# A change to a kernel

A Trainium2 kernel in raw Bass. Each change is traced through the code before it is run; then its result is given, and at the end why.

## The inputs

From the reference program:

~~~python
kernel_name = 'mk_early_fusion_d1_tok_img1024_r4_37cdb2'
~~~

The reference program's inputs, by name, type and shape:

~~~text
x: float32 [4, 5, 128, 128]
txt: float32 [4, 512, 256]
L0_tok_W: float32 [320, 256]
L0_tok_gamma: float32 [256]
L0_attn_norm_w: float32 [256]
L0_attn_Wq: float32 [256, 1024]
L0_attn_Wkv: float32 [256, 2048]
L0_attn_Wout: float32 [1024, 256]
L0_attn_Wg: float32 [256, 16]
L0_ffn_gate_w: float32 [256, 8]
L0_ffn_w1: float32 [8, 256, 1024]
L0_ffn_w2: float32 [8, 1024, 256]
~~~

## The kernel

This version passes the check below. Parts that the changes do not touch are left out, as marked.

~~~python
from contextlib import ExitStack
import concourse.bass as bass
from concourse import mybir
F32 = mybir.dt.float32
F32R = mybir.dt.float32r
F16 = mybir.dt.float16
BF16 = mybir.dt.bfloat16
U32 = mybir.dt.uint32
ALU = mybir.AluOpType
ACT = mybir.ActivationFunctionType
AX = mybir.AxisListType
ds = bass.ds
P = 128
PATCH = 8
# ... lines 15 to 45 left out
def fusion_block_kernel(nc, x, txt, tok_W, tok_gamma, norm_w, Wq, Wkv, Wout, Wg, gate_w, w1, w2, out):
    B, C_IN, IMG, _ = x.shape
    _, N_TXT, D = txt.shape
    GRID = IMG // PATCH
    N_IMG = GRID * GRID
    N = N_IMG + N_TXT
    NT = N // P
    NTI = N_IMG // P
    DC = D // P
    INNER = Wq.shape[1]
    HEADS = Wg.shape[1]
    DH = INNER // HEADS
    PAIRS = HEADS // 2
    COUPLES = PAIRS // 2
    E, _, HID = w1.shape
    HC = HID // P
    CAP = int(2.0 * N / E)
    SLOTS = B * CAP
    ST = SLOTS // P
    HALF = 384
    TH = HALF // P
    ROWS = C_IN * PATCH
    SHIFTS = 3
    TAPS = -(-PATCH // SHIFTS)
    VCOLS = INNER + HEADS
    V_PIECES = [(t, h0, 5, 0) for t in range(NT) for h0 in (0, 5)] + [(t, 10, 6, HEADS) for t in range(NT)]
    NV, V_EARLY, V_INNER = len(V_PIECES), 2 * NT, 6
    SCALE = float(DH) ** -0.5
    assert (N, SLOTS, DC, NT, DH) == (2 * HALF, 2 * HALF, 2, 6, 64)
    x2_dram = nc.dram_tensor("ffn_rows", (B * N, D), F32, kind="Internal").ap()
    p_dram = nc.dram_tensor("router_probs", (B * E, N), F32, kind="Internal").ap()
    picks_dram = nc.dram_tensor("picked_tokens", (B * E, 2, CAP), F32, kind="Internal").ap()
    out_rows = out.rearrange("b n d -> (b n) d")
    top = ExitStack()
    with top:
        def sem(name):
            return top.enter_context(nc.semaphore(name))
        const_in = sem("const_in")
        qk_w_in = sem("qk_w_in")
        v_w_in = sem("v_w_in")
        o_w_in = sem("o_w_in")
        v_w_cut = sem("v_w_cut")
# ... lines 88 to 93 stand in the diff
        h_copied = sem("h_copied")
        pair_w = sem("pair_w")
        tok_full = sem("tok_full")
# ... lines 97 to 99 left out
        ln2 = sem("ln2")
# ... lines 101 to 127 left out
        at_hi = sem("at_hi")
        at_lo = sem("at_lo")
        op_full = sem("op_full")
# ... lines 131 to 136 stand in the diff
        soft = sem("soft")
        logit_exp = sem("logit_exp")
        probs_ready = sem("probs_ready")
# ... lines 140 to 165 left out
        def is_last_couple(c):
            return isinstance(c, int) and c == COUPLES - 1
        def wait_apart(eng, s, value):
            eng.wait_ge(s, value)
            eng.sem_inc(fence, 1)
# ... lines 171 to 173 left out
        RING32 = 3
        LN_STEPS = 11
# ... lines 176 to 181 stand in the diff
            def sb_small(name, shape, dt):
                return small.enter_context(nc.sbuf_tensor(name, shape, dt))
# ... lines 184 to 187 left out
            wq_raw = sb("wq_raw", [P, DC, INNER], F32)
            wk_raw = sb("wk_raw", [P, DC, INNER], F32)
            stage = sb("stage", [P, DC * VCOLS], F32)
            wv = [sb(f"wv_{s}", [P, DC, VCOLS], F32R) for s in ("hi", "lo")]
            wo = [sb(f"wo_{s}", [P, PAIRS, D], F32R) for s in ("hi", "lo")]
            wp = [[sb(f"wp{u}_{s}", [P, 2, DC, P], F32R) for s in ("hi", "lo")] for u in range(2)]
            tok_w = sb("tok_w", [P, TAPS, D], F32)
            gamma = sb("gamma", [P, D], F32)
            nw = sb("nw", [P, DC], F32)
            gw = sb("gw", [P, DC, E], F32)
# ... lines 198 to 200 left out
            img = sb("img", [P, GRID, IMG], F32)
            h = sb("h", [P, NT, D], F32)
            xn = sb("xn", [P, NT, D], F32)
            xT = [sb(f"xT_{s}", [P, DC, N], F32R) for s in ("hi", "lo")]
            cut = [[sb(f"cut_{w}_{s}", [P, N], F16) for s in ("hi", "lo")] for w in "qk"]
            key_both = sb("key_both", [P, 2, 2, N], F16)
            key_max = sb("key_max", [P, 2, 2, N], F16)
            query_both = sb("query_both", [P, 2, 2, N], F16)
            query_max = sb("query_max", [P, 2, 2, N], F16)
# ... lines 210 to 215 left out
            aT = [sb(f"aT_{s}", [P, 2, N], F32R) for s in ("hi", "lo")]
# ... lines 217 to 225 left out
            pT = sb("pT", [E, N], F32)
            h_next = stage[:, 0:NT * D].rearrange("p (t d) -> p t d", t=NT)
            x2T = img[:].rearrange("p a b -> p (a b)")[:, 0:DC * N].rearrange("p (c n) -> p c n", c=DC)
# ... lines 229 to 235 left out
            tr_b = ps("tr_b", [P, 512])
            o_v = o_b[:, 0:NT * (DH + 1)].rearrange("p (t d) -> p t d", t=NT)
# ... lines 238 to 261 stand in the diff
                        hi, lo = cut[which]
                        done = spread_q if which == 0 else spread_k
                        for hd in range(2):
# ... lines 265 to 269 left out
                            for dst, src in moves:
                                sp.dma_start(dst, src[half, :]).then_inc(done, 16)
                    def max_row(n, u, hd):
                        sp.wait_ge(mt_copied, 2 * n + hd + 1)
                        sp.dma_start(query_max[64:65, u, hd, :], m_row[:, hd, :]).then_inc(spread_m[hd], 16)
                    def pair_step(n, u):
                        sp.wait_ge(st_full, 12 * n)
# ... lines 277 to 280 left out
                    def batch(b, more):
                        with sp.Fori(0, COUPLES - 1) as c:
                            pair_step(PAIRS * b + 2 * c, 0)
                            pair_step(PAIRS * b + 2 * c + 1, 1)
                        n = PAIRS * b + PAIRS - 1
                        pair_step(n - 1, 0)
                        max_row(n, 1, 1)
                        if more:
                            sp.wait_ge(st_full, 12 * n)
                            spread(0, n + 1, 0)
                            spread(1, n + 1, 0)
                        sp.wait_ge(op_added, 3 * COUPLES * (b + 1))
                        dst = out_rows[ds(b * N, N), :].rearrange("(t p) d -> p t d", p=P)
# ... lines 294 to 302 stand in the diff
                    with sp.Fori(0, B - 1) as b:
                        batch(b, True)
# ... lines 305 to 310 stand in the diff
                    pool.memset(ident_b[:], 0.0)
                    pool.memset(mask_q[:], 0.0)
# ... lines 313 to 322 left out
                    def split_pair(n, p, u):
                        wait_apart(pool, pj_free, 4 * n + PJ_CREDIT - 4)
                        cols = ds(p * P, P)
# ... lines 326 to 331 left out
                    def split_pairs(b, first_couple, couples):
                        with pool.Fori(first_couple, couples) as c:
                            for u in range(2):
# ... lines 335 to 348 stand in the diff
                            load_text(pool, b + 1, h_next, txt_in)
                        store_probs(b - 1)
                        split_pairs(b, 2, COUPLES)
# ... lines 352 to 357 left out
                    pool.wait_ge(v_w_cut, 2)
                    pool.dma_start(stage[:, 0:PAIRS * D].rearrange("p (k n) -> p k n", k=PAIRS),
                                   Wout.rearrange("(k p) n -> p k n", p=P)).then_inc(o_w_in, 16)
                    split_pairs(0, 1, COUPLES)
                    next_image(0)
                    pool.wait_ge(o_w_cut, 2)
                    load_text(pool, 1, h_next, txt_in)
# ... lines 365 to 370 stand in the diff
                    def three_terms(dst, lhs, rhs, first, last):
                        terms = [(0, 0), (1, 0), (0, 1)]
                        for i, (a, c) in enumerate(terms):
                            mm = pe.matmul(dst, lhs[a], rhs[c], start=first and i == 0, stop=last and i == 2)
                        return mm
                    def project(which, half, n, u):
                        pe.wait_ge(pj_free, 4 * n + 2 * which + half + 1 + PJ_CREDIT - 2)
                        for c in range(DC):
                            mm = three_terms(
                                pj_b[:, half, 0:HALF],
                                [w[:, which, c, :] for w in wp[u]],
                                [t[:, c, HALF * half:HALF * half + HALF] for t in xT],
                                c == 0, c == DC - 1)
                        mm.then_inc(pj_full, 1)
                    def max_piece(n, u, hd, i):
                        pe.wait_ge(mx_free, 12 * n + 6 * hd + i + 1)
                        at = 0
                        for q, k0, w, _ in MAX_PIECES[i]:
                            dst = mx_b[:, i % 2, at:at + w]
                            diag = k0 <= q * P < k0 + w
                            mm = pe.matmul(dst, query_both[:, u, hd, q * P:q * P + P],
# ... lines 392 to 401 left out
                    def score_piece(n, u, hd, i):
                        pe.wait_ge(st_free, 12 * n + 6 * hd + i + 1)
                        at = 0
                        for j, q0, w in SCORE_PIECES[i]:
                            dst = st_b[:, i % 2, at:at + w]
                            ks = slice(j * P, j * P + P)
                            diag = q0 == j * P
                            pe.matmul(dst, key_both[:, u, hd, ks], query_both[:, u, hd, q0:q0 + w],
                                      start=True, stop=False)
                            mm = pe.matmul(dst, key_max[0:65, u, hd, ks], query_max[0:65, u, hd, q0:q0 + w],
# ... lines 412 to 417 left out
                    def weigh_values(n, hd, head, tiles):
# ... lines 419 to 421 left out
                        for q in tiles:
                            for j in range(q + 1):
                                ps_ = slice(PROB_AT[j, q], PROB_AT[j, q] + P)
                                first, last = j == 0, j == q
                                pe.matmul(o_v[:, q, 0:DH + 1], p_hi[:, hd, ps_], v_hi[:, j, ds(head, 1), :],
                                          start=first, stop=False)
                                pe.matmul(o_v[:, q, 0:DH], p_hi[:, hd, ps_], v_lo[:, j, ds(head, 1), :],
                                          start=False, stop=False)
                                mm = pe.matmul(o_v[:, q, 0:DH + 1], p_lo[:, hd, ps_], v_hi[:, j, ds(head, 1), :],
# ... lines 431 to 441 left out
                    def project_out(c, couple, k):
# ... lines 443 to 447 left out
                        for t in range(2):
                            tok = slice((2 * k + t) * P, (2 * k + t) * P + P)
                            for u in range(2):
                                mm = three_terms(pj_b[:, k % 2, D * t:D * t + D],
                                                 [a[:, u, tok] for a in aT],
                                                 [w[:, ds(2 * c + u, 1), :] for w in wo],
                                                 u == 0, u == 1)
                        mm.then_inc(op_full, 1)
                    def project_tokens(b, t, arrived, count):
                        pe.wait_ge(arrived, count)
                        for k in range(TAPS):
                            rows = ROWS * min(SHIFTS, PATCH - SHIFTS * k)
                            gr = GRID // NTI
                            lhs = img[0:rows, gr * t:gr * t + gr, SHIFTS * k:IMG:PATCH]
                            mm = pe.matmul(pj_b[:, t, 0:D], lhs, tok_w[0:rows, k, :],
                                           start=k == 0, stop=k == TAPS - 1)
                        mm.then_inc(tok_full, 1)
                    def turn_x(b, i):
# ... lines 466 to 469 left out
                        for t in range(TH):
                            mm = pe.transpose(pj_b[:, half, t * P:t * P + P],
                                              xn[:, TH * half + t, c * P:c * P + P], ident[:])
                        mm.then_inc(xt_full, 1)
                    def first_head(b, c, u, first, more, router):
                        p = 2 * c + u
                        n = PAIRS * b + p
# ... lines 477 to 480 left out
                        couple = COUPLES * b + c - 1
                        if first:
                            pe.wait_ge(v_lo_done, NV * (b + 1))
                        max_piece(n, u, 1, 0)
                        max_piece(n, u, 1, 1)
                        if turn:
                            turn_x(b + 1, 0)
# ... lines 488 to 498 stand in the diff
                        if front:
                            pe.wait_ge(pj_free, PJ_CREDIT + 4 * (n + 2))
                            pe.wait_ge(op_added, 3 * couple)
                            project_tokens(b + 1, 0, img_in, 16 * IMG_DMAS * (b + 1))
# ... lines 503 to 507 left out
                            project_out(c - 1, couple, 0)
                        max_piece(n, u, 1, 3)
# ... lines 510 to 523 stand in the diff
                        if front:
                            project_tokens(b + 1, 1, img_in, 16 * IMG_DMAS * (b + 1))
                        if out_now:
# ... lines 527 to 540 left out
                    def second_head(b, c, u, first, more, router):
                        p = 2 * c + u
                        n = PAIRS * b + p
# ... lines 544 to 576 left out
                        if ahead:
                            done = 3 * (COUPLES * b + c)
                            project_next(to, par, 0, done if u == 1 or is_first_couple(c) else done - 3)
# ... lines 580 to 588 left out
                        if ahead:
                            project(0, 1, to, par)
# ... lines 591 to 599 left out
                        if ahead:
                            project(1, 0, to, par)
# ... lines 602 to 604 left out
                        if ahead:
                            project(1, 1, to, par)
# ... lines 607 to 609 left out
                    def project_next(n, u, half, added):
                        pe.wait_ge(pair_w, 4 * n + 4)
                        pe.wait_ge(op_added, added)
                        project(0, half, n, u)
# ... lines 614 to 618 left out
                    def finish(b, more):
                        n = PAIRS * b + PAIRS - 1
# ... lines 621 to 630 left out
                        if more:
                            for i in range(V_INNER + 4, V_EARLY):
                                value_piece(b + 1, i)
                        pe.wait_ge(pj_free, PJ_CREDIT + 4 * (n + (2 if more else 1)))
                        for k in range(NT // 2):
                            project_out(COUPLES - 1, COUPLES * b + COUPLES - 1, k)
                    def value_piece(b, i):
                        if i == 0:
                            pe.wait_ge(xt_lo, 4 * (b + 1))
                            pe.wait_ge(v_w_cut, 2)
                            pe.wait_ge(mx_free, 2 + 12 * PAIRS * b)
                        if i == V_INNER:
                            pe.wait_ge(st_free, 2 + 12 * PAIRS * b)
                        if i == V_EARLY + 2:
                            pe.wait_ge(mx_free, 2 + 12 * PAIRS * b + 6)
                        before = [j for j in range(i) if v_bank[j] == v_bank[i]]
                        if before:
                            pe.wait_ge(v_lo_done, NV * b + before[-1] + 1)
                        t, h0, nh, ng = V_PIECES[i]
                        w = nh * DH + ng
                        for c in range(DC):
                            mm = three_terms(four[v_bank[i]][:, 0:w],
                                             [a[:, c, t * P:t * P + P] for a in xT],
                                             [a[:, c, h0 * DH:h0 * DH + w] for a in wv],
                                             c == 0, c == DC - 1)
                        mm.then_inc(v_full, 1)
                    def first_maxima(b):
                        pe.wait_ge(v_lo_done, NV * b + V_EARLY)
                        pe.wait_ge(spread_q, SPREAD * (PAIRS * b + 1))
# ... lines 660 to 665 stand in the diff
                    def turn_x2(b, i):
                        c, half = i // 2, i % 2
                        if i == 0:
                            pe.wait_ge(x2_ready, b + 1)
# ... lines 670 to 672 left out
                        for t in range(TH):
                            mm = pe.transpose(o_b[:, t * P:t * P + P], xn[:, TH * half + t, c * P:c * P + P], ident[:])
                        mm.then_inc(x2t_full, 1)
                    def logits(b):
                        pe.wait_ge(x2t_copied, 4 * (b + 1))
                        for t in range(NT):
                            for c in range(DC):
                                mm = pe.matmul(o_b[:, t * E:t * E + E], x2T[:, c, t * P:t * P + P], gw[:, c, :],
                                               start=c == 0, stop=c == DC - 1)
# ... lines 682 to 688 left out
                    def batch(b, more):
                        with pe.Fori(1, COUPLES - 1) as c:
                            couple_step(b, c, more)
                        couple_step(b, COUPLES - 1, more)
                        finish(b, more)
                        if more:
                            first_maxima(b + 1)
# ... lines 696 to 703 stand in the diff
                                turn_x2(b, i)
                            logits(b)
# ... lines 706 to 714 stand in the diff
                    project_next(0, 0, 0, 0)
                    project(0, 1, 0, 0)
                    project(1, 0, 0, 0)
                    project(1, 1, 0, 0)
                    for i in range(V_EARLY):
                        value_piece(0, i)
                    first_maxima(0)
# ... lines 722 to 727 stand in the diff
                    batch(B - 1, False)
                @block.scalar
                def _(act):
                    def split_projection(which, half, n):
                        if half == 0:
                            act.wait_ge(spread_q if which == 0 else spread_k, SPREAD * n)
                        act.wait_ge(pj_full, 4 * n + 2 * which + half + 1)
                        act.activation(cut[which][0][:, HALF * half:HALF * half + HALF],
                                       pj_b[:, half, 0:HALF], ACT.Copy).then_inc(pj_hi, 1)
# ... lines 737 to 757 left out
                    def root(k, src, dst):
                        act.wait_ge(root_in, k + 1)
                        act.activation(dst, src, ACT.Sqrt).then_inc(root_out, 1)
# ... lines 761 to 765 left out
                    def first_head(b, c, u, first, more, router):
                        n = PAIRS * b + 2 * c + u
                        front = is_last_couple(c) and u == 0 and more
                        turn = is_last_couple(c) and u == 1 and more
                        if turn:
# ... lines 771 to 790 stand in the diff
                        max_row(n, 1)
                        exponentials(n, 0, 4)
# ... lines 793 to 799 left out
                    def second_head(b, c, u, first, more, router):
                        n = PAIRS * b + 2 * c + u
                        before = COUPLES * b + c - (1 if u == 0 else 0)
# ... lines 803 to 817 left out
                        if ahead:
                            split_projection(0, 0, to)
# ... lines 820 to 824 left out
                        if ahead:
                            split_projection(0, 1, to)
# ... lines 827 to 831 left out
                        if ahead:
                            split_projection(1, 0, to)
                            split_projection(1, 1, to)
# ... lines 835 to 845 left out
                    def value_piece(b, i):
                        t, h0, nh, ng = V_PIECES[i]
                        act.wait_ge(v_full, NV * b + i + 1)
                        if ng:
                            act.activation(gate[:, t, :], four[v_bank[i]][:, nh * DH:nh * DH + ng], ACT.Exp, scale=-1.0)
                        act.activation(v_hi[:, t, h0:h0 + nh, 0:DH],
                                       four[v_bank[i]][:, 0:nh * DH].rearrange("p (h d) -> p h d", d=DH),
                                       ACT.Copy).then_inc(v_hi_done, 1)
                    def batch(b, more):
                        with act.Fori(1, COUPLES - 1) as c:
                            couple_step(b, c, more)
                        couple_step(b, COUPLES - 1, more)
                        for half in range(2):
# ... lines 859 to 861 left out
                            turned_outputs(PAIRS * b + PAIRS - 1, 1, COUPLES * b + COUPLES - 1, half)
                        if more:
# ... lines 864 to 871 stand in the diff
                            couple_step(b + 1, 0, True, True)
                        else:
# ... lines 874 to 880 left out
                                       ACT.Copy).then_inc(x2t_copied, 1)
                    def exp_logits(b):
# ... lines 883 to 897 stand in the diff
                        turned_x(0, i)
                    for which in range(2):
                        for half in range(2):
                            split_projection(which, half, 0)
# ... lines 902 to 907 stand in the diff
                    batch(B - 1, False)
                @block.vector
                def _(dve):
                    def split_projection(which, half, n):
                        dve.wait_ge(pj_hi, 4 * n + 2 * which + half + 1)
                        cols = slice(HALF * half, HALF * half + HALF)
                        dve.tensor_tensor(cut[which][1][:, cols], pj_b[:, half, 0:HALF], cut[which][0][:, cols],
                                          ALU.subtract).then_inc(pj_free, 1)
# ... lines 916 to 933 left out
                    def normalise(n, hd, head):
                        k = 2 * n + hd
                        dve.wait_ge(pv_done, PV_CREDIT + k + 1)
                        dve.tensor_tensor(den[:, 0, :], o_v[:, :, DH], gate[:, :, ds(head, 1)].rearrange("p t a -> p (t a)"),
# ... lines 938 to 974 left out
                        dve.wait_ge(root_out, 2 * b + 1)
                        dve.reciprocal(rt[:, 2, 0:NTI], rt[:, 1, 0:NTI]).then_inc(ln, 1)
# ... lines 977 to 983 stand in the diff
                            s = dve.tensor_scalar(xn[:, t, :], pj_b[:, t, 0:D], mv[:, t, 0:1], rt[:, 2, t:t + 1],
                                                  ALU.subtract, ALU.mult)
                        chain(s, 4, ln, LN_STEPS * b)
                        for t in range(NTI):
                            s = dve.tensor_tensor(to[:, t, :], xn[:, t, :], gamma[:], ALU.mult)
                        s.then_inc(ln, 1)
                    def moments(b, src, arrived, count):
                        dve.wait_ge(arrived, count)
                        dve.wait_ge(ln, LN_STEPS * b + 5)
                        for t in range(NT):
                            s = dve.bn_stats(stats[:, t, :], src[:, t, :])
# ... lines 995 to 1003 left out
                    def normed_x(b, src):
# ... lines 1005 to 1011 left out
                        for t in range(NT):
                            s = dve.tensor_scalar(xn[:, t, :], src[:, t, :], mv[:, t, 0:1], rt[:, 3, t:t + 1],
# ... lines 1014 to 1022 left out
                    def first_head(b, c, u, first, more, router):
                        p = 2 * c + u
                        n = PAIRS * b + p
# ... lines 1026 to 1028 left out
                        couple = COUPLES * b + c - 1
# ... lines 1030 to 1032 left out
                            normed_x2(b - 1, True)
                        if not first:
                            normalise(n - 1, 0, 2 * p - 2)
# ... lines 1036 to 1059 stand in the diff
                            token_moments(b + 1)
                        low_part(n, 0, 3)
                        if front:
# ... lines 1063 to 1067 left out
                    def second_head(b, c, u, first, more, router):
                        p = 2 * c + u
                        n = PAIRS * b + p
# ... lines 1071 to 1099 left out
                        if ahead:
                            split_projection(0, 0, to)
# ... lines 1102 to 1108 left out
                        if ahead:
                            split_projection(0, 1, to)
# ... lines 1111 to 1121 left out
                        if ahead:
                            split_projection(1, 0, to)
                            split_projection(1, 1, to)
# ... lines 1125 to 1135 left out
                    def value_piece(b, i):
                        t, h0, nh, ng = V_PIECES[i]
                        dve.wait_ge(v_hi_done, NV * b + i + 1)
                        dve.tensor_tensor(v_lo[:, t, h0:h0 + nh, :],
                                          four[v_bank[i]][:, 0:nh * DH].rearrange("p (h d) -> p h d", d=DH),
                                          v_hi[:, t, h0:h0 + nh, 0:DH], ALU.subtract).then_inc(v_lo_done, 1)
                        if i == NV - 1:
                            dve.tensor_scalar(gate[:], gate[:], 1.0, None, ALU.add).then_inc(gate_ready, 1)
                    def finish(b, more):
                        n = PAIRS * b + PAIRS - 1
# ... lines 1146 to 1152 left out
                        if more:
                            for i in range(V_INNER + 4, V_EARLY):
                                value_piece(b + 1, i)
                        for k in range(NT // 2):
                            add_out(b, COUPLES * b + COUPLES - 1, k)
                    def x2_moments(b, tiles):
                        dve.wait_ge(op_added, 3 * COUPLES * (b + 1))
                        for t in tiles:
                            s = dve.bn_stats(stats[:, t, :], h[:, t, :])
                        if tiles[-1] == NT - 1:
                            s.then_inc(ln2, 1)
# ... lines 1164 to 1168 left out
                        chain(s, 2, ln2, LN2_STEPS * b)
                        dve.tensor_scalar(rt[:, 0, :], mv[:, :, 1], LN_EPS, None, ALU.add).then_inc(root2_in, 1)
                    def normed_x2(b, more):
                        dve.wait_ge(root2_out, b + 1)
                        chain(dve.reciprocal(rt[:, 2, :], rt[:, 1, :]), 3, ln2, LN2_STEPS * b)
                        if more:
                            dve.wait_ge(xt_full, 4 * (b + 2))
                        for t in range(NT):
                            s = dve.tensor_scalar(xn[:, t, :], h[:, t, :], mv[:, t, 0:1], rt[:, 2, t:t + 1],
                                                  ALU.subtract, ALU.mult)
                        s.then_inc(x2_ready, 1)
                    def first_maxima(b):
                        for i in range(NPIECE):
                            max_piece(PAIRS * b, 0, i)
                        join_maxima(PAIRS * b, 0)
# ... lines 1184 to 1201 left out
                    def batch(b, more):
                        with dve.Fori(1, COUPLES - 1) as c:
                            couple_step(b, c, more)
                        couple_step(b, COUPLES - 1, more)
                        finish(b, more)
                        if more:
                            first_maxima(b + 1)
# ... lines 1209 to 1219 stand in the diff
                        else:
                            x2_moments(b, tuple(range(NT)))
# ... lines 1222 to 1230 left out
                    stage_v = stage[:].rearrange("p (c n) -> p c n", c=DC)
                    stage_o = stage[:, 0:PAIRS * D].rearrange("p (k n) -> p k n", k=PAIRS)
                    def split_staged(w, src, arrived, bytes_, done):
                        dve.wait_ge(arrived, bytes_)
# ... lines 1235 to 1241 stand in the diff
                    normed_tokens(0, h)
                    moments(0, h, txt_in_0, 16)
                    variance(0)
                    normed_x(0, h)
                    for i in range(4):
                        turned_x(0, i)
# ... lines 1248 to 1260 stand in the diff
                        batch(b, True)
                    batch(B - 1, False)
# ... lines 1263 to 1265 left out
            with exp:
# ... lines 1267 to 1270 left out
                R = B * E
# ... lines 1272 to 1274 left out
                W1C = DC * HID * 2 // W_CUTS
# ... lines 1276 to 1285 left out
                w1_raw = sbe("w1_raw", [P, DC * HID], F32)
                w2_raw = sbe("w2_raw", [P, HC * D], F32)
                w1s = [[sbe(f"w1_{u}_{s}", [P, DC * HID], F32R) for s in ("hi", "lo")] for u in range(2)]
                w2s = [[sbe(f"w2_{u}_{s}", [P, HC * D], F32R) for s in ("hi", "lo")] for u in range(2)]
                rows = [sbe(f"rows_{u}", [P, ST, D], F32) for u in range(2)]
                gT = [sbe(f"gT_{s}", [P, DC, SLOTS], F32R) for s in ("hi", "lo")]
# ... lines 1292 to 1299 left out
                def load_picks(eng, entries):
                    eng.wait_ge(picks_stored, 16)
                    rows_of = P // B
                    for b in entries:
                        src = picks_dram[E * b:E * b + E].rearrange("e k (p t) -> p (e k) t", t=ST)
                        dst = picks[rows_of * b:rows_of * b + rows_of].rearrange("p e k t -> p (e k) t")
                        eng.dma_start(dst, src).then_inc(picks_in, 16)
                with nc.Block() as block:
                    @block.sync
                    def _(sp):
                        def load_weights(e):
                            sp.wait_ge(w_cut_lo, W_CUTS * e)
                            sp.dma_start(w1_raw[:].rearrange("p (c n) -> p c n", c=DC),
                                         w1[ds(e, 1)].rearrange("a (c p) n -> (a p) c n", p=P)).then_inc(w_raw_in, 16)
# ... lines 1314 to 1320 stand in the diff
                        load_weights(0)
                        sp.wait_ge(pick, PICKED + 2)
                        sp.dma_start(second[:], halves[R:2 * R]).then_inc(second_in, 16)
                        sp.wait_ge(pick, MERGED)
                        sp.dma_start(picks_dram[:], best[:]).then_inc(picks_stored, 16)
                        load_picks(sp, (0, 1))
                        with sp.Fori(1, E) as e:
                            load_weights(e)
                    @block.gpsimd
                    def _(pool):
                        def fetch_rows(e, u):
                            if not isinstance(e, int) or e > 1:
                                pool.wait_ge(scattered, 16 * ST * (e - 1))
                            pool.tensor_copy(ids_now[u][:], picks[:, ds(e, 1), 1, :].rearrange("p a t -> p (a t)")).then_inc(ids_copied, 1)
                            wait_apart(pool, ids_copied, e + 1)
                            for t in range(ST):
                                pool.indirect_dma_start(
                                    out=rows[u][:, t, :], out_offset=None, in_=x2_dram,
# ... lines 1339 to 1359 left out
                        pool.wait_ge(picks_in, 16 * B)
# ... lines 1361 to 1371 left out
                    def _(pe):
                        def three_terms(dst, lhs, rhs, first, last):
                            terms = [(0, 0), (1, 0), (0, 1)]
                            for i, (a, c) in enumerate(terms):
                                mm = pe.matmul(dst, lhs[a], rhs[c], start=first and i == 0, stop=last and i == 2)
# ... lines 1377 to 1386 left out
                        def first_layer(e, u, g):
# ... lines 1388 to 1390 left out
                            for k in range(HC):
                                i = HC * g + k
                                pe.wait_ge(h_lo_done, 2 * HC * e + i + 1)
                                for c in range(DC):
                                    mm = three_terms(h_b[:, i % H_CREDIT, 0:HALF],
                                                     [w[:, c * HID + k * P:c * HID + k * P + P] for w in w1s[u]],
                                                     [a[:, c, HALF * g:HALF * g + HALF] for a in gT],
                                                     c == 0, c == DC - 1)
# ... lines 1399 to 1465 left out
                    def _(dve):
# ... lines 1467 to 1479 left out
                        def outputs(e, g):
                            if g == 0:
                                dve.wait_ge(scattered, 16 * ST * e)
                            for t in range(TH):
                                i = TH * g + t
                                dve.wait_ge(y_full, ST * (e + 1) + i + 1)
                                dve.tensor_scalar(ys[:, i, :], y_b[:, i % 2, 0:D],
                                                  picks[:, ds(e, 1), 0, i:i + 1].rearrange("p a t -> p (a t)"), None,
# ... lines 1488 to 1505 left out
                        dve.tensor_scalar(row_base[:, 0:1], row_u[:, 1:2], float(N), None, ALU.mult).then_inc(row_id, 1)
# ... lines 1507 to 1534 left out
                        dve.wait_ge(picks_in, 16 * B)
# ... lines 1536 to 1543 left out
def kernel(**inputs):
# ... lines 1545 to 1554 left out
    B, _, img, _ = inputs["x"].shape
    _, n_txt, d = inputs["txt"].shape
    shape = (B, (img // PATCH) ** 2 + n_txt, d)
# ... lines 1558 to 1561 left out
~~~

## The check

Each version is built for the chip and then run in the instruction-level simulator with its race detector on. The run must end, and the outputs must be finite and agree with the reference within bounds. A version can fail by a data race, a semaphore race, a deadlock, NaN or inf, wrong values, a read of memory that it has not written, or a refusal by the build. The simulator fills memory that was never written with NaN and refuses most reads of bytes that still belong to an earlier tile.

## Change 1, to the kernel above

~~~diff
--- before.py
+++ after.py
@@ -88,6 +88,7 @@
         o_w_cut = sem("o_w_cut")
         consts = sem("consts")
         img_in_0 = sem("img_in_0")
+        img_in_last = sem("img_in_last")
         img_in = sem("img_in")
         txt_in_0 = sem("txt_in_0")
         txt_in = sem("txt_in")
@@ -131,6 +132,7 @@
         op_added = sem("op_added")
         x2_ready = sem("x2_ready")
         h_stored = sem("h_stored")
+        x2_stored = sem("x2_stored")
         x2t_full = sem("x2t_full")
         x2t_copied = sem("x2t_copied")
         logits_full = sem("logits_full")
@@ -176,6 +178,7 @@
         LN2_STEPS = 3
         SOFT_STEPS = 4
         IMG_DMAS = SHIFTS * C_IN
+        CONSTS_IN = 16 * (1 + SHIFTS + DC + 1)
         H_CREDIT = 4
         small = ExitStack()
         with small:
@@ -238,24 +241,20 @@
             four = [st_b[:, 0], st_b[:, 1], mx_b[:, 0], mx_b[:, 1]]
             v_bank = [2 + i % 2 if i < V_INNER else (i - (V_INNER if i < V_EARLY else V_EARLY)) % 4
                       for i in range(NV)]
-            def load_image(eng, b, done):
-                for g in range(SHIFTS):
-                    for c in range(C_IN):
-                        r = ROWS * g + PATCH * c
-                        src = x[ds(b, 1), c].rearrange("a (g q) w -> (a q) g w", q=PATCH)
-                        eng.dma_start(img[r:r + PATCH, :, 0:IMG - g], src[:, :, g:IMG]).then_inc(done, 16)
+            def load_image(eng, b, g, done):
+                for c in range(C_IN):
+                    r = ROWS * g + PATCH * c
+                    src = x[ds(b, 1), c].rearrange("a (g q) w -> (a q) g w", q=PATCH)
+                    eng.dma_start(img[r:r + PATCH, :, 0:IMG - g], src[:, :, g:IMG]).then_inc(done, 16)
             def load_text(eng, b, to, done):
                 src = txt[ds(b, 1)].rearrange("a (t p) d -> (a p) t d", p=P)
                 eng.dma_start(to[:, NTI:NT, :], src).then_inc(done, 16)
             with nc.Block() as block:
                 @block.sync
                 def _(sp):
-                    load_image(sp, 0, img_in_0)
+                    for g in range(SHIFTS - 1):
+                        load_image(sp, 0, g, img_in_0)
                     load_text(sp, 0, h, txt_in_0)
-                    stage_v = stage[:].rearrange("p (c n) -> p c n", c=DC)
-                    wv_src = Wkv.rearrange("(c p) n -> p c n", p=P)
-                    sp.dma_start(stage_v[:, :, 0:INNER], wv_src[:, :, INNER:2 * INNER]).then_inc(v_w_in, 16)
-                    sp.dma_start(stage_v[:, :, INNER:VCOLS], Wg.rearrange("(c p) n -> p c n", p=P)).then_inc(v_w_in, 16)
                     def spread(which, n, u):
                         sp.wait_ge(pj_free, PJ_CREDIT + 4 * n + 2 * which + 2)
                         both, one = (query_both, query_max) if which == 0 else (key_both, key_max)
@@ -294,9 +293,6 @@
                         sp.dma_start(dst, h[:]).then_inc(h_stored, 16)
                         if more:
                             max_row(n + 1, 0, 0)
-                        sp.wait_ge(x2_ready, b + 1)
-                        dst = x2_dram[ds(b * N, N), :].rearrange("(t p) d -> p t d", p=P)
-                        sp.dma_start(dst, xn[:]).then_inc(h_stored, 16)
                     spread(0, 0, 0)
                     spread(1, 0, 0)
                     max_row(0, 0, 0)
@@ -305,6 +301,11 @@
                     batch(B - 1, False)
                 @block.gpsimd
                 def _(pool):
+                    stage_v = stage[:].rearrange("p (c n) -> p c n", c=DC)
+                    wv_src = Wkv.rearrange("(c p) n -> p c n", p=P)
+                    pool.dma_start(stage_v[:, :, 0:INNER], wv_src[:, :, INNER:2 * INNER]).then_inc(v_w_in, 16)
+                    pool.dma_start(stage_v[:, :, INNER:VCOLS], Wg.rearrange("(c p) n -> p c n", p=P)).then_inc(v_w_in, 16)
+                    load_image(pool, 0, SHIFTS - 1, img_in_last)
                     pool.dma_start(wq_raw[:], Wq.rearrange("(c p) n -> p c n", p=P)).then_inc(qk_w_in, 16)
                     pool.dma_start(wk_raw[:], Wkv.rearrange("(c p) n -> p c n", p=P)[:, :, 0:INNER]).then_inc(qk_w_in, 16)
                     pool.memset(ident[:], 0.0)
@@ -335,14 +336,20 @@
                                 split_pair(PAIRS * b + 2 * c + u, 2 * c + u, u)
                     def next_image(b):
                         pool.wait_ge(tok_full, NTI * (b + 1))
-                        load_image(pool, b + 1, img_in)
+                        for g in range(SHIFTS):
+                            load_image(pool, b + 1, g, img_in)
+                    def store_x2(b):
+                        pool.wait_ge(x2_ready, b + 1)
+                        dst = x2_dram[ds(b * N, N), :].rearrange("(t p) d -> p t d", p=P)
+                        pool.dma_start(dst, xn[:]).then_inc(x2_stored, 16)
                     def store_probs(b):
                         pool.wait_ge(pt_copied, 2 * (b + 1))
                         pool.dma_start(p_dram[ds(b * E, E), :], pT[:]).then_inc(p_stored, 16)
                     def batch(b, more):
                         split_pairs(b, 0, 2)
+                        store_x2(b - 1)
                         wait_apart(pool, x_ready, b + 1)
-                        wait_apart(pool, h_stored, 32 * b)
+                        wait_apart(pool, h_stored, 16 * b)
                         pool.tensor_copy(h[:], h_next).then_inc(h_copied, 1)
                         if more:
                             pool.wait_ge(h_copied, b)
@@ -365,6 +372,7 @@
                     with pool.Fori(1, B - 1) as b:
                         batch(b, True)
                     batch(B - 1, False)
+                    store_x2(B - 1)
                     store_probs(B - 1)
                 @block.tensor
                 def _(pe):
@@ -488,11 +496,7 @@
                             turn_x(b + 1, 1)
                         pe.wait_ge(spread_m[0], 16 * (n + 1))
                         score_piece(n, u, 0, 0)
-                        if first:
-                            project_next(n + 1, 1 - u, 0, 3 * COUPLES * b)
                         score_piece(n, u, 0, 1)
-                        if first:
-                            project(0, 1, n + 1, 1 - u)
                         if turn:
                             turn_x(b + 1, 2)
                             turn_x(b + 1, 3)
@@ -510,14 +514,10 @@
                         score_piece(n, u, 0, 2)
                         if router:
                             turn_x2(b - 1, 0)
-                        if first:
-                            project(1, 0, n + 1, 1 - u)
-                        else:
+                        if not first:
                             weigh_values(n - 1, 1, 2 * p - 1, (0, 1, 2))
                         max_piece(n, u, 1, 4)
                         score_piece(n, u, 0, 3)
-                        if first:
-                            project(1, 1, n + 1, 1 - u)
                         if router:
                             turn_x2(b - 1, 1)
                         max_piece(n, u, 1, 5)
@@ -660,6 +660,11 @@
                         pe.wait_ge(spread_k, SPREAD * (PAIRS * b + 1))
                         for i in range(NPIECE):
                             max_piece(PAIRS * b, 0, 0, i)
+                    def project_second(b, i):
+                        if i == 0:
+                            project_next(PAIRS * b + 1, 1, 0, 3 * COUPLES * b)
+                        else:
+                            project(i // 2, i % 2, PAIRS * b + 1, 1)
                     def turn_first_maxima(b):
                         pe.wait_ge(at_lo, 2 * PAIRS * b)
                         turn_maxima(PAIRS * b, 0)
@@ -696,8 +701,9 @@
                             value_piece(b + 1, V_EARLY)
                             value_piece(b + 1, V_EARLY + 1)
                             turn_first_maxima(b + 1)
-                            for i in range(V_EARLY + 2, NV):
-                                value_piece(b + 1, i)
+                            for i in range(4):
+                                value_piece(b + 1, V_EARLY + 2 + i)
+                                project_second(b + 1, i)
                             couple_step(b + 1, 0, True, True)
                         else:
                             for i in range(4):
@@ -706,9 +712,10 @@
                             turn_probs(b)
                     pe.sem_inc(pv_done, PV_CREDIT)
                     pe.wait_ge(consts, 3)
-                    pe.wait_ge(const_in, 16 * (1 + PATCH + DC + 1))
+                    pe.wait_ge(const_in, CONSTS_IN)
+                    pe.wait_ge(img_in_last, 16 * C_IN)
                     for t in range(NTI):
-                        project_tokens(0, t, img_in_0, 16 * IMG_DMAS)
+                        project_tokens(0, t, img_in_0, 16 * C_IN * (SHIFTS - 1))
                     for i in range(4):
                         turn_x(0, i)
                     pe.wait_ge(xt_lo, 4)
@@ -722,6 +729,8 @@
                     for i in range(V_EARLY, NV):
                         value_piece(0, i)
                     turn_first_maxima(0)
+                    for i in range(4):
+                        project_second(0, i)
                     couple_step(0, 0, True)
                     with pe.Fori(0, B - 1) as b:
                         batch(b, True)
@@ -771,20 +780,13 @@
                             turned_x(b + 1, 0)
                             turned_x(b + 1, 1)
                         exponentials(n, 0, 0)
-                        if first:
-                            split_projection(0, 0, n + 1)
-                            split_projection(0, 1, n + 1)
                         if turn:
                             turned_x(b + 1, 2)
                             turned_x(b + 1, 3)
                         exponentials(n, 0, 1)
-                        if first:
-                            split_projection(1, 0, n + 1)
                         exponentials(n, 0, 2)
                         if router:
                             turned_x2(b - 1, 0)
-                        if first:
-                            split_projection(1, 1, n + 1)
                         exponentials(n, 0, 3)
                         if router:
                             turned_x2(b - 1, 1)
@@ -864,8 +866,9 @@
                             for i in range(V_INNER + 4, V_EARLY + 2):
                                 value_piece(b + 1, i)
                             max_row(PAIRS * (b + 1), 0)
-                            for i in range(V_EARLY + 2, NV):
-                                value_piece(b + 1, i)
+                            for i in range(4):
+                                value_piece(b + 1, V_EARLY + 2 + i)
+                                split_projection(i // 2, i % 2, PAIRS * (b + 1) + 1)
                         act.wait_ge(root2_in, b + 1)
                         act.activation(rt[:, 1, :], rt[:, 0, :], ACT.Sqrt).then_inc(root2_out, 1)
                         if more:
@@ -883,15 +886,15 @@
                         act.wait_ge(soft, SOFT_STEPS * b + 2)
                         act.activation(probs[:], probs[:], ACT.Exp).then_inc(logit_exp, 1)
                     act.dma_start(gamma[:], tok_gamma.rearrange("(a d) -> a d", a=1).broadcast_to([P, D])).then_inc(const_in, 16)
-                    for k in range(PATCH):
-                        g = k % SHIFTS
-                        src = tok_W.rearrange("(r q) d -> r q d", q=PATCH)[:, k, :]
-                        act.dma_start(tok_w[ROWS * g:ROWS * g + ROWS, k // SHIFTS, :], src).then_inc(const_in, 16)
+                    for g in range(SHIFTS):
+                        taps = len(range(g, PATCH, SHIFTS))
+                        src = tok_W.rearrange("(r q) d -> r q d", q=PATCH)[:, g:PATCH:SHIFTS, :]
+                        act.dma_start(tok_w[ROWS * g:ROWS * g + ROWS, 0:taps, :], src).then_inc(const_in, 16)
                     for c in range(DC):
                         act.dma_start(nw[:, c:c + 1], norm_w.rearrange("(c p a) -> c p a", p=P, a=1)[c]).then_inc(const_in, 16)
                     act.dma_start(gw[:], gate_w.rearrange("(c p) e -> p c e", p=P)).then_inc(const_in, 16)
                     act.sem_inc(st_free, 2)
-                    act.wait_ge(const_in, 16 * (1 + PATCH + DC + 1))
+                    act.wait_ge(const_in, CONSTS_IN)
                     root(0, rt[:, 0, 0:NTI], rt[:, 1, 0:NTI])
                     root(1, rt[:, 0, :], rt[:, 1, :])
                     for i in range(4):
@@ -902,6 +905,8 @@
                     for i in range(NV):
                         value_piece(0, i)
                     max_row(0, 0)
+                    for i in range(4):
+                        split_projection(i // 2, i % 2, 1)
                     couple_step(0, 0, True)
                     with act.Fori(0, B - 1) as b:
                         batch(b, True)
@@ -977,7 +982,7 @@
                     def normed_tokens(b, to):
                         dve.wait_ge(ln, LN_STEPS * b + 3)
                         if not isinstance(b, int):
-                            dve.wait_ge(h_stored, 32 * (b - 1))
+                            dve.wait_ge(x2_stored, 16 * (b - 1))
                             dve.wait_ge(x2t_full, 4 * (b - 1))
                             dve.wait_ge(h_copied, b - 1)
                         for t in range(NTI):
@@ -1036,24 +1041,16 @@
                         if turn:
                             for i in range(4):
                                 turned_x(b + 1, i)
-                        if first:
-                            split_projection(0, 0, n + 1)
                         max_piece(n, 1, 2)
                         if out_now:
                             add_out(b, couple, 0)
                         max_piece(n, 1, 3)
                         low_part(n, 0, 0)
-                        if first:
-                            split_projection(0, 1, n + 1)
                         max_piece(n, 1, 4)
                         max_piece(n, 1, 5)
                         join_maxima(n, 1)
                         low_part(n, 0, 1)
-                        if first:
-                            split_projection(1, 0, n + 1)
                         low_part(n, 0, 2)
-                        if first:
-                            split_projection(1, 1, n + 1)
                         if out_now:
                             add_out(b, couple, 1)
                         if front:
@@ -1209,11 +1206,11 @@
                             value_piece(b + 1, V_EARLY)
                             value_piece(b + 1, V_EARLY + 1)
                             x2_moments(b, (0, 1, 2))
-                            value_piece(b + 1, V_EARLY + 2)
-                            value_piece(b + 1, V_EARLY + 3)
-                            x2_moments(b, (3, 4, 5))
-                            value_piece(b + 1, V_EARLY + 4)
-                            value_piece(b + 1, V_EARLY + 5)
+                            for i in range(4):
+                                value_piece(b + 1, V_EARLY + 2 + i)
+                                split_projection(i // 2, i % 2, PAIRS * (b + 1) + 1)
+                                if i == 1:
+                                    x2_moments(b, (3, 4, 5))
                             x2_variance(b)
                             dve.wait_ge(gate_ready, b + 2)
                             couple_step(b + 1, 0, True, True)
@@ -1235,7 +1232,8 @@
                         dve.tensor_copy(w[0][:], src).then_inc(done, 1)
                         dve.wait_ge(done, 1)
                         dve.tensor_tensor(w[1][:], src, w[0][:], ALU.subtract).then_inc(done, 1)
-                    dve.wait_ge(const_in, 16 * (1 + PATCH + DC + 1))
+                    split_staged(wv, stage_v, v_w_in, 32, v_w_cut)
+                    dve.wait_ge(const_in, CONSTS_IN)
                     token_moments(0)
                     token_variance(0)
                     token_inverse(0)
@@ -1248,13 +1246,14 @@
                     for which in range(2):
                         for half in range(2):
                             split_projection(which, half, 0)
-                    split_staged(wv, stage_v, v_w_in, 32, v_w_cut)
                     for i in range(V_EARLY):
                         value_piece(0, i)
                     first_maxima(0)
                     for i in range(V_EARLY, NV):
                         value_piece(0, i)
                     dve.wait_ge(gate_ready, 1)
+                    for i in range(4):
+                        split_projection(i // 2, i % 2, 1)
                     split_staged(wo, stage_o, o_w_in, 16, o_w_cut)
                     couple_step(0, 0, True)
                     with dve.Fori(0, B - 1) as b:
@@ -1314,7 +1313,8 @@
                             sp.dma_start(w2_raw[:].rearrange("p (k n) -> p k n", k=HC),
                                          w2[ds(e, 1)].rearrange("a (k p) n -> (a p) k n", p=P)).then_inc(w_raw_in, 16)
                         sp.wait_ge(p_stored, 16 * B)
-                        sp.wait_ge(h_stored, 32 * B)
+                        sp.wait_ge(h_stored, 16 * B)
+                        sp.wait_ge(x2_stored, 16 * B)
                         for half in range(2):
                             sp.dma_start(router[0][R * half:R * half + R, :],
                                          p_dram[:, HALF * half:HALF * half + HALF]).then_inc(rows_in, 16)
~~~

### Trace

1. Hunks, in order.
- New semaphores `img_in_last` and `x2_stored`. New constant `CONSTS_IN = 16*(1+SHIFTS+DC+1)`.
- `load_image` takes one shift `g`. SP loads shifts 0 and 1 of image 0, and gpsimd loads shift 2.
- The Wv/Wg loads into `stage` move from SP to gpsimd.
- The x2 store from `xn` moves from SP to gpsimd as `store_x2`, counted on `x2_stored`. `h_stored` drops to 16 per image.
- The four projections of pair `PAIRS*b+1` leave `first_head` and go between the last four value pieces (PE, ACT, DVE). For image 0 they follow the value pieces. They touch `pj_b`, `cut`, `pj_full`, `pj_hi`, `pj_free`.
- The `tok_w` loads go from 8 DMAs to 3.
- `normed_tokens` waits on `x2_stored`. DVE splits `wv` first. The second block waits on both stores.

2. Constants. DMAs on `const_in`: gamma 1, `tok_w` 3, `nw` 2, `gw` 1, which is 7, so 112. `CONSTS_IN` = 16*(1+3+2+1) = 112. PE, ACT and DVE all wait for the full total, so no partial count is used.

3. Does the strided `tok_W` load place the same bytes? The old code sent k to group k%3, slot k//3. For g=0 the slice 0:8:3 gives k=0,3,6 in slots 0..2. For g=1 it gives 1,4,7. For g=2 it gives 2,5 with `taps`=2. Source and destination are both [ROWS, taps, D], with the last dim contiguous. For k=2 `project_tokens` reads `ROWS*min(3, 8-6)` rows, which excludes the unwritten slot 2 of group 2. The bytes match.

4. Image 0. SP issues 2*C_IN DMAs on `img_in_0`, and PE waits for `16*C_IN*(SHIFTS-1)`. gpsimd issues C_IN on `img_in_last`, and PE waits for `16*C_IN` before its first `project_tokens`. For later images `next_image` loops g over 3 values, giving IMG_DMAS per image on `img_in`, as `first_head` expects. The unwritten tail of a shifted row is at columns IMG-g and up. The largest column read is 3k plus a multiple of 8, at k=2 at most IMG-2. Group 2 (tail from IMG-2) is read only for k=0 and 1, up to IMG-5, and group 1 (tail at IMG-1) reaches IMG-2. All are written.

5. `stage`. gpsimd issues two loads, 32 on `v_w_in`. DVE's `split_staged(wv, stage_v, v_w_in, 32, v_w_cut)` now comes first, after `stage_v` is defined. gpsimd overwrites `stage` with Wout only after `wait_ge(v_w_cut, 2)`. DVE waits here only for DMAs issued at the head of the gpsimd stream, so no cycle forms. PE still waits `v_w_cut, 2` at value piece 0.

6. Can `xn` be overwritten before the new store has read it? `normed_x2(b)` increments `x2_ready` to b+1, and `store_x2(b)` waits for b+1. The next writer is the token path: batch b calls `normed_tokens(b+1)`, which waits for `x2_stored` at 16*b.
- b=0: value 0, nothing stored yet.
- b=1: value 16, the store of x2(0), issued in gpsimd's `batch(1)`.
- The last batch has `more` False and no such call.
Store k+1 cannot be in flight with store k, because `x2_ready` k+2 comes after this wait. A full multiple of 16 therefore means one finished store, as the Trainium skill's DMA page requires of shared completion semaphores.

7. `h`. The gpsimd copy used to wait 32*b, which also implied that `normed_x2(b-1)` had read `h`. Does 16*b lose that? `store_x2(b-1)` stands just above it and waits `x2_ready` >= b, incremented by the last `tensor_scalar` that reads `h`. That closes the DVE read against the gpsimd write. The SP store of `h` is one DMA per image, so 16*b is exact. SP could issue store b+1 only after `op_added` of the next image. The diff leaves the adds' own ordering against the copy alone, and that line is not printed.

8. Does `store_x2(b-1)` in the gpsimd stream cause a deadlock? Before it, `split_pairs(b,0,2)` reaches n=PAIRS*b+3, needing `pj_free` through pair PAIRS*b+1, which is projected even before couple 0. Then it needs `x2_ready` b, from `normed_x2(b-1, True)` in DVE's `couple_step(b,0)`. That depends on `root2_out` and `xt_full`, both produced earlier and neither waiting on the `h` copy. The last image is covered by `store_x2(B-1)` after the loop, fed by the tail `normed_x2`.

9. `project_second(b+1, i)` on PE. n=PAIRS*(b+1)+1.
- i=0 waits `pair_w` 4n+4. gpsimd's `split_pair(n)` needs `pj_free` only through pair n-2, all in batch b. gpsimd's remaining waits before that (`pt_copied` and `tok_full` among them) are on earlier work.
- It also waits `op_added` 3*COUPLES*(b+1), met by DVE `finish(b)`, which precedes its last six value pieces. So `project_out` no longer holds `pj_b`.
- `pj_free` for i=0 is 4n-1+PJ_CREDIT and for i=1 4n+PJ_CREDIT, both from pair n-1. i=2 needs DVE split 0, and i=3 needs split 1.

10. The three orders. PE: value 14, P0, value 15, P1, value 16, P2, value 17, P3. ACT, after `max_row`, and DVE run value, split in the same sequence. P2 waits for DVE split 0, which stands before DVE's value 15, so there is no cycle. V_EARLY+2+4 = 18 = NV, so no piece is lost. DVE's `x2_moments` for tiles 3..5 stays between pieces 15 and 16. ACT's `root2_in` wait stays after its loop.

11. `cut` overwrite. ACT's split waits `spread_q`/`spread_k` at SPREAD*n, meaning pair n-1 has been spread. SP issues that at the end of batch b, and for image 0 in `spread(0,0,0)` and `spread(1,0,0)`. The spread of pair n into half 1 still waits `st_full` 12*(n-1) in `pair_step`, so `query_both` and `key_both` are not overwritten early. On one `pj_b` bank PE, ACT and DVE follow each other by `pj_full`, `pj_hi`, `pj_free`, so there is no bank collision.

12. Image 0. PE: values, `turn_first_maxima(0)`, four projections. ACT: values, `max_row(0,0)`, splits. DVE: values, splits, then `wo`. gpsimd's Wout load waits on `v_w_cut`. The split of pair 1's weights is in unprinted prologue lines, but `split_pairs(0, 1, COUPLES)` starts at couple 1, so couple 0 is handled before it.

13. Second block. SP waits `h_stored` 16*B and `x2_stored` 16*B, matching B stores each. The row gather from `x2_dram` comes behind `picks_in`, which follows these waits.

14. Weighing. All counts agree, and each moved read has a writer and a wait. The riskiest access is the gpsimd store of `xn`, closed by `dve.wait_ge(x2_stored, 16 * (b - 1))`. Next is the `h` copy, closed by the `x2_ready` wait in `store_x2(b-1)`. Some risk remains in unprinted waits that the removed projections may have carried. The forecast is a pass.

Verdict before the run: it passes the check (chance of passing: 82 in 100).

### Result

The version failed with a data race.

~~~text
RaceCondition: Single-core race (core 0)
WRITE(xn) without proper synchronization with prior op READ(xn) that updates x2_stored to 48, but this WRITE only waited on x2_stored >= 32. The prior op is SDMA packets on SWDGE queue 0 (qPoolDynamic) engines 0,1,2,3,4,5,6,7,8,9,10,11,12,13,14,15 (#62 on engine 0).
Prior Instruction I-789 :  PL DMACopy wait:S[x2_ready]>=3 out=[dt.float32@ffn_rows_set+393216:[[256, 128], [32768, 6], [1, 256]]] in=[dt.float32@xn_set:[[1536, 128], [256, 6], [1, 256]]] queue=qPoolDynamic mode=Copy oob_is_err=True cce_op=AluOpType.bypass single_packet=False ant_dge_precooked=False  update:S[x2_stored]+=16
Current Instruction I-9919 : DVE TensorScalarPtr wait:S[ln2]>=12 out=[dt.float32@xn_set:[[1536, 128], [1, 256]]] in=[dt.float32@h_set:[[1536, 128], [1, 256]], dt.float32@mv_set:[[12, 128], [1, 1]], dt.float32@rt_set+12:[[36, 128], [1, 1]]] op0=AluOpType.subtract reverse0=False op1=AluOpType.mult reverse1=False apply_transpose=False is_tensor_scalar_addr=False is_scalar_tensor_tensor=False is_tensor_tensor_scan=False negate_second_output=False 
~~~

## Trying a fix

The message names two instructions. I-789 waits `x2_ready` >= 3 and raises `x2_stored` to 48: it is `store_x2(2)`. I-9919 reads `h`, writes `xn` and waits `ln2` >= 12 = 3*3+3: it is `normed_x2(3, False)`. DVE last waited in `normed_tokens(3)`, for 16*(3-1) = 32, so the third store may still read `xn`. Step 6 saw that the last batch makes no such call but overlooked this writer. The old `h_stored` wait for 32*b before the `h` copy likely covered it through `h_copied`; the change cut that to 16*b. The repair makes the last `normed_x2` wait for 16*b = 48. A wait there leaves the `h` copy free of the `xn` store. With `more` set, `normed_tokens(b + 1)` already waits for 16*b.

~~~diff
--- before.py
+++ after.py
@@ -1171,4 +1171,6 @@
                         if more:
                             dve.wait_ge(xt_full, 4 * (b + 2))
+                        else:
+                            dve.wait_ge(x2_stored, 16 * b)
                         for t in range(NT):
                             s = dve.tensor_scalar(xn[:, t, :], h[:, t, :], mv[:, t, 0:1], rt[:, 2, t:t + 1],
~~~

The last `normed_x2` now waits for `x2_stored` >= 48, the full count of three stores, before it overwrites `xn`. The fourth store waits for `x2_ready` 4, raised only afterwards, so it cannot fill that count. `store_x2(2)` is issued early in gpsimd's last batch and needs only `x2_ready` 3, so no cycle forms. The remaining risk is a hidden fault in the tail or at the start of the second block, where left-out lines matter. Chance of passing: 87 in 100.

The patched version passed the check.

The run confirms that the full count of three stores at the last `normed_x2` was the order missing; the patched version was not run on a chip. The patch cures the fault. It gives up only the overlap of the last write of `xn` with the store before it. Restoring a wait for that store before gpsimd's last `h` copy would be another place, if the adds follow `h_copied`; that rests on left-out lines.

## Why change 1 failed

The rule is the Trainium skill's DMA page: only the full completion count shows that a DMA has ended, so an engine's later write to the DMA's source is ordered once it follows a wait for that count. Before the change, gpsimd's wait before its last `h` copy was for 96, a count that held the finished `xn` store of every earlier image. A chip has the same missing order, though almost a whole image of work lies between, so corruption there is probably rare; that is inferred, and no run on a chip is shown.

The trace in hindsight. Step 6 went wrong. It says "The next writer is the token path" and then lists "The last batch has `more` False and no such call" as if that closed the matter. Without that call the next writer of `xn` is the last `normed_x2`, whose printed waits are `root2_out`, the `ln2` chain and, only if `more`, `xt_full`. Following image 3 by hand shows that none of them concerns `x2_stored`.

The claim in the same step that store k+1 cannot be in flight with store k fails for k = 2 in the failing version, since `x2_ready` reaches 4 without a wait for the third store. In the patched version it holds.

Step 7 asked what `32 * b` had implied but answered only for DVE's read of `h`. It missed the completed DMA read of `xn`. The `x2_ready` wait in `store_x2` shows that the store may start, not that it has ended.

Step 14 then named the token-path wait as closing the riskiest access, which holds only for batches with `more`. Its sentence "each moved read has a writer and a wait" fails for the same reason.

To carry over. When a DMA store gets its own semaphore and an older combined wait shrinks, list every later writer of the stored buffer, the last iteration's included, and find for each writing engine what orders it after that store's end, such as a wait that reaches that store's full count, its own or one that it is ordered after. A path that is skipped in the last iteration takes its waits with it.
